# A change to a kernel

A Trainium2 kernel in raw Bass. Each change is traced through the code before it is run; then its result is given, and at the end why.

## The inputs

From the reference program:

~~~python
kernel_name = 'mk_xattn_ffn_d4_seqx_r8_0d60da'
~~~

The reference program's inputs, by name, type and shape:

~~~text
x: float32 [16, 56, 128]
ctx_1024: float32 [16, 1500, 128]
mask_BxS2_bf1: bool [16, 1500]
mask_BxS2_bk0: bool [16, 1500]
L0_xattn_Wq: float32 [128, 128]
L0_xattn_bq: float32 [128]
L0_xattn_Wk: float32 [128, 128]
L0_xattn_bk: float32 [128]
L0_xattn_Wv: float32 [128, 128]
L0_xattn_bv: float32 [128]
L0_xattn_Wo: float32 [128, 128]
L0_xattn_bo: float32 [128]
L0_ffn_W1: float32 [512, 128]
L0_ffn_b1: float32 [512]
L0_ffn_W2: float32 [128, 512]
L0_ffn_b2: float32 [128]
L1_xattn_ln_x_g: float32 [128]
L1_xattn_ln_x_b: float32 [128]
L1_xattn_ln_l_g: float32 [128]
L1_xattn_ln_l_b: float32 [128]
L1_xattn_q_gamma: float32 [64]
L1_xattn_k_gamma: float32 [64]
L1_xattn_W_q: float32 [128, 128]
L1_xattn_W_kv: float32 [128, 256]
L1_xattn_W_out: float32 [128, 128]
L1_xattn_b_out: float32 [128]
L1_ffn_Wg: float32 [128, 8]
L1_ffn_bg: float32 [8]
L1_ffn_W1: float32 [8, 128, 512]
L1_ffn_b1: float32 [8, 512]
L1_ffn_W2: float32 [8, 512, 128]
L1_ffn_b2: float32 [8, 128]
L2_xattn_ln1_s: float32 [128]
L2_xattn_ln1_b: float32 [128]
L2_xattn_lnc_s: float32 [128]
L2_xattn_lnc_b: float32 [128]
L2_xattn_Wq: float32 [128, 1024]
L2_xattn_Wkv: float32 [128, 2048]
L2_xattn_null_kv: float32 [2, 64]
L2_xattn_Wo: float32 [1024, 128]
L2_xattn_lno_s: float32 [128]
L2_xattn_lno_b: float32 [128]
L2_ffn_router_w: float32 [128, 8]
L2_ffn_router_b: float32 [8]
L2_ffn_w1: float32 [8, 128, 256]
L2_ffn_b1: float32 [8, 256]
L2_ffn_w2: float32 [8, 256, 128]
L2_ffn_b2: float32 [8, 128]
L3_xattn_Wq: float32 [128, 128]
L3_xattn_Wk: float32 [128, 128]
L3_xattn_Wv: float32 [128, 128]
L3_xattn_Wo: float32 [128, 128]
L3_xattn_bo: float32 [128]
L3_ffn_W_fc: float32 [512, 128]
L3_ffn_ln_w: float32 [512]
L3_ffn_ln_b: float32 [512]
L3_ffn_W_proj: float32 [128, 512]
~~~

## The kernel

This version passes the check below. Parts that the changes do not touch are left out, as marked.

~~~python
from collections import namedtuple
from contextlib import ExitStack
import concourse.bass as bass
from concourse import mybir
from concourse.alu_op_type import AluOpType as ALU
F32 = mybir.dt.float32
U8 = mybir.dt.uint8
BF16 = mybir.dt.bfloat16
ACT = mybir.ActivationFunctionType
AX = mybir.AxisListType
P = 128
B, Q, S2 = 16, 56, 1500
TOK = B * Q
TT = 2 * Q
NTT = TOK // TT
CH, NCH = 125, 12
HALF = 4 * TT
BANK = 512
FLT_MAX = 3.4028234663852886e38
# ... lines 20 to 35 left out
        sb = lambda name, shape, dt=F32: ctx.enter_context(nc.sbuf_tensor(name, shape, dt))
        self.nc = nc
        self.xT = sb("xT", [P, TOK])
        self.xnT = sb("xnT", [P, TOK])
        self.xn = sb("xn", [TT, NTT, P])
        self.stats = sb("stats", [TT, NTT, 6])
# ... lines 42 to 47 left out
        self.ctx_mv = sb("ctx_mv", [CH, B, NCH, 2])
        self.ident = self.const[:, C_ID:C_ID + P]
    def v(self, name, k=0, rows=P):
        c = Vectors.at[name] + k
        return self.vec[0:rows, c:c + 1]
def semaphores(ctx, nc, prefix, names):
    s = namedtuple("Semaphores", names)(*(nc.alloc_semaphore(name=prefix + n) for n in names.split()))
    ctx.callback(clear_semaphores, nc, list(s))
    return s
# ... lines 57 to 66 left out
LN_SEMS = "ln_tok ln_var ln_rstd ln_norm ln_feat ln_done"
# ... lines 68 to 89 left out
def ln_dve(dve, k, s, ps, link, eps, scale=None, bias=None, feature_major=True, meanwhile=None):
    nc = k.nc
    src = lambda t: ps[0:TT, t // 4, (t % 4) * P:(t % 4 + 1) * P]
# ... lines 93 to 133 left out
        self.last = [x for x in steps if x[1] not in {p[1] for p in prep}]
# ... lines 135 to 140 left out
    def before(self, kind, b, eng=None):
# ... lines 142 to 187 left out
KC = 12
LAST_CHUNK = S2 - P
LAST_TWICE = KC * P - S2
VW = 18
TWO_BF16_MINUS_ONES = -1.0058441162109375
RING = 4
class SmallHeadUnits:
# ... lines 195 to 198 left out
        self.units = list(self.prologue)
# ... lines 200 to 225 left out
    def filled(self, *what):
        return self.place[what] + 1
    def bank(self, *what):
        return 4 + self.place[what] % RING
    def emptied(self, *what):
        i = self.place[what]
        return self.units[i][3], self.count[i]
# ... lines 233 to 235 left out
def attention_16_small_heads(nc, k, name, src, scale, masked, weights=None):
    D, A = "D", "A"
    plan = SmallHeadUnits()
    NM = 1 if masked else 0
    NC = len(COMBOS)
    SROWS = 16 * NC + NM
    ROWS = SROWS + 2
# ... lines 243 to 245 left out
    with ExitStack() as ctx:
        sb = lambda n, shape, dt=F32: ctx.enter_context(nc.sbuf_tensor(name + n, shape, dt))
        PS = ctx.enter_context(nc.psum_tensor(name + "ps", [P, 8, BANK], F32))
# ... lines 249 to 252 left out
        ctx_loaded = (s.ctx_loaded0, s.ctx_loaded1, s.ctx_loaded2)
# ... lines 254 to 259 left out
        QS = sb("query_stack", [ROWS, 4, 4, TT], BF16)
        V = sb("values", [P, 2, KC * 8 * VW + 32 - VW])
        CT = sb("ctxT", [P, 3, S2])
        PT = sb("probsT", [P, 2, KC, 4, TT])
# ... lines 264 to 269 left out
        W = sb("w", [P, 6, P])
# ... lines 271 to 274 left out
        DUP = sb("not_twice", [P, 1])
# ... lines 276 to 278 left out
        if masked:
            MR = sb("mask", [P, 2, S2], U8)
# ... lines 281 to 283 left out
            BP = sb("bias_permuted", [P, 2])
# ... lines 285 to 299 left out
        def wait_emptied(eng, which):
            e, n = which
            eng.wait_ge(s.emptied_a if e == A else s.emptied_d, n)
# ... lines 303 to 313 left out
        def _(sp):
# ... lines 315 to 323 left out
            def stack(h):
                b, u = divmod(h, 2)
                slot = h % 4
                rows = slice(u, P, 2)
# ... lines 328 to 374 left out
        def _(pe):
# ... lines 376 to 391 left out
            def values(h, part):
# ... lines 393 to 542 left out
        def _(act):
            def empty(what, i, j, e):
                bank = plan.bank(what, i, j)
                act.wait_ge(s.filled, plan.filled(what, i, j))
                if what == "S":
                    h, tau = divmod(i, 4)
                    if h >= 2 and tau == 0 and j == 0:
                        act.wait_ge(s.pv_done, 4 * h - 4)
                    ins = nc.scalar.activation(PT[:, h % 2, 4 * j:4 * j + 4, tau, :],
                                               PS[:, bank, 0:HALF].rearrange("p (c n) -> p c n", c=4), ACT.Exp)
                elif what == "K":
                    if i >= 2:
                        act.wait_ge(s.parts_ready, NS * (i - 1))
                    to = KF[:, i % 2, j * 500:(j + 1) * 500]
                    if masked:
                        act.wait_ge(s.bias_ready, 1)
                        ins = nc.scalar.activation(to, PS[:, bank, 0:500], ACT.Identity, bias=BP[:, 1:2])
                    else:
                        ins = nc.scalar.copy(to, PS[:, bank, 0:500])
                elif what == "V":
                    if i >= 2:
                        act.wait_ge(s.pv_done, 8 * i - 8)
                    act.wait_ge(s.ones_ready, 4)
                    at = PS[:, bank, :].rearrange("p (c t n) -> p c t n", c=4, t=8)
                    to = columns(i % 2, slice(4 * j, 4 * j + 4))[:, :, :, 0:16]
                    if j < 2:
                        ins = nc.scalar.copy(to, at)
                    else:
                        act.wait_ge(s.dup_set, 3)
                        nc.scalar.copy(to[:, 0:3], at[:, 0:3])
                        ins = nc.scalar.mul(to[:, 3], at[:, 3], DUP[:])
                elif what == "M":
                    ins = nc.scalar.copy(QS[96:ROWS, i % 4].rearrange("p t n -> p (t n)"), PS[0:2 + NM, bank, 0:HALF])
                ins.then_inc(s.emptied_a, 1)
            def float_mask(b, thirds=range(3)):
                for j in thirds:
# ... lines 579 to 583 left out
                    nc.scalar.copy(MF[:, at], MR[:, b % 2, at]).then_inc(s.mask_float, 1)
            def key_high(b, thirds=range(3)):
                for j in thirds:
                    if masked:
                        act.wait_ge(s.keys_masked, b + 1)
                    else:
                        wait_emptied(act, plan.emptied("K", b, j))
# ... lines 591 to 594 left out
                    nc.scalar.copy(KP[:, b % 2, 0, at], KF[:, b % 2, at]).then_inc(s.hi_ready, 1)
            def copy_sums(h):
                act.wait_ge(s.pv_done, 4 * h + 4)
                if h >= 2:
                    wait_emptied(act, plan.emptied("R", h - 2, 0))
                nc.scalar.copy(OS[:, h % 2, :], PS[:, 3, h % 2 * TT:(h % 2 + 1) * TT]).then_inc(s.os_copied, 1)
            if masked:
                nc.scalar.copy(PI[:].rearrange("p (f t u) -> p f t u", u=2, t=4), halves_inner(k.ident)).then_inc(s.perm_ready, 1)
            act.wait_ge(s.w_loaded, 16)
# ... lines 604 to 606 left out
            nc.scalar.copy(WV[:].rearrange("p (t n) -> p t n", t=8),
                           W[:, 2:4, :].rearrange("p a (g n) -> p (a g) n", n=32)[:, :, 0:16]).then_inc(s.wv_ready, 1)
# ... lines 609 to 614 left out
            if masked:
                for h in range(2):
                    nc.scalar.activation(PS[:, h, 0:HALF], PS[:, h, 0:HALF], ACT.Identity, bias=BP[:, 0:1]).then_inc(s.biased, 1)
            act.wait_ge(s.scale_ready, 1)
            for h in range(2):
                if masked:
                    act.wait_ge(s.biased, h + 1)
                for j in range(2):
                    nc.scalar.mul(query_part(0, h)[:, :, j, :], projected(h), HS[:, j:j + 1]).then_inc(s.q0_ready, 1)
            act.wait_ge(s.parts_ready, 1)
            nc.scalar.copy(KP[:, 0, 1], KF[:, 0, :]).then_inc(s.parts_ready, 1)
            for h in range(2):
                act.wait_ge(s.rest_ready, 2 * h + 2)
                nc.scalar.copy(query_part(1, h), rest[:, h * B // 2:(h + 1) * B // 2]).then_inc(s.q1_ready, 1)
            nc.scalar.copy(IB[:], k.ident[0:TT, 0:TT]).then_inc(s.ident_ready, 1)
# ... lines 630 to 632 left out
            for h in range(2):
                for x in range(2):
                    nc.scalar.mul(WO[:, h, x, :], W[:, 4 + h, :], pair_mask[:, x:x + 1]).then_inc(s.out_w_ready, 1)
# ... lines 636 to 665 left out
        def _(dve):
            link = Chain(dve, s.dve_chain)
            def empty(what, i, j, e):
                bank = plan.bank(what, i, j)
                dve.wait_ge(s.filled, plan.filled(what, i, j))
                if what == "R":
                    link(nc.vector.reciprocal(PS[:, bank, 0:TT], PS[:, bank, 0:TT]))
                    nc.vector.tensor_tensor(Am[:, i % 2, :], OS[:, i % 2, :], PS[:, bank, 0:TT], ALU.mult
                                            ).then_inc(s.emptied_d, 1)
                elif what == "Y":
                    x = k.xT[:, i * Q:(i + 1) * Q]
                    nc.vector.scalar_tensor_tensor(x, PS[:, bank, 0:Q], bout[:], x, ALU.add, ALU.add
                                                   ).then_inc(s.emptied_d, 1)
# ... lines 679 to 695 left out
            if masked:
                dve.wait_ge(s.bias_pe, 1)
                nc.vector.tensor_copy(BP[:], PS[:, 3, 480:482]).then_inc(s.bias_ready, 1)
            nc.vector.tensor_scalar(HS[:], head_mask, scale, None, ALU.mult).then_inc(s.scale_ready, 1)
# ... lines 700 to 727 left out
class RingUnits:
    def __init__(self, units, first_bank, ring):
        self.units, self.first_bank, self.ring = units, first_bank, ring
# ... lines 731 to 736 left out
    def filled(self, *what):
        return self.place[what] + 1
    def bank(self, *what):
        return self.first_bank + self.place[what] % self.ring
    def emptied(self, *what):
        i = self.place[what]
        return self.units[i][3], self.count[i]
    def before(self, *what):
        i = self.place[what] - self.ring
        return (self.units[i][3], self.count[i]) if i >= 0 else None
def latent_units():
    keys = lambda b: [("K", b, j, "D") for j in range(3)]
    turned_keys = lambda b: [("T2", b, j, "ADA"[j]) for j in range(3)]
    units = keys(0) + turned_keys(0) + keys(1)
    for n in range(B):
        if n + 2 < B:
            units += keys(n + 2)
        if n:
# ... lines 755 to 782 stand in the diff
        sp.dma_start(self.MR[:, b % 2, :], self.src["mask_some"][b].partition_broadcast(TT)).then_inc(self.mask_loaded[b % 2], 16)
    def sync(self, sp):
        sp.dma_start(self.W[:], self.src["L1_attn_w"]).then_inc(self.s.w_loaded, 16)
        for b in range(2):
            self.load_raw(sp, b)
            self.load_turned(sp, b)
            self.load_mask(sp, b)
def latent_attention(nc, k, src, ahead):
    name, H, HD = "L1", 2, 64
    KEYS = S2 + Q
    KCOL = KEYS // 4
    REST = S2 - 3 * KCOL
    plan = latent_units()
# ... lines 796 to 804 stand in the diff
        GW = sb("w_scaled", [P, 2, P])
        WF = sb("w_centred", [P, P])
        GV = sb("w_values_scaled", [P, P])
        VT = sb("w_values_turned", [P, P])
        WVO = sb("w_values_out", [P, 2, H, P])
        CEN = sb("centring", [P, P])
        BB = sb("bias_spread", [P, CH])
        BK = sb("key_bias", [CH, P])
        BV = sb("value_bias", [P, 1])
# ... lines 814 to 820 stand in the diff
        MA = sb("maskadd", [TT, 2, KEYS])
        SM = sb("masked", [TT, KEYS])
        PR = sb("probs", [TT, KEYS])
        PT = sb("probsT", [CH, NCH + 1, TT])
        Qd = sb("queries", [P, B, H, Q])
        kT = sb("kT", [P, TOK])
# ... lines 827 to 834 stand in the diff
        ve = sb("ve", [CH, B, NCH])
        rs = sb("rs", [CH, B, NCH])
        ss = sb("ss", [CH, 24])
        rk = sb("rk", [CH, 24])
        ssum = sb("sums", [TT, 2])
# ... lines 840 to 845 stand in the diff
        def wait_emptied(eng, which):
            e, n = which
            eng.wait_ge(s.emptied_a if e == "A" else s.emptied_d, n)
        block = ctx.enter_context(nc.Block())
# ... lines 850 to 863 stand in the diff
                bank = plan.bank(what, b, j)
                if plan.before(what, b, j):
                    wait_emptied(pe, plan.before(what, b, j))
                if what == "K":
                    pe.wait_ge(ctxt_loaded[b % 2], 16 * (b // 2 + 1))
                    if b == 0 and j == 1:
                        pe.wait_ge(s.products_ready, 1)
# ... lines 871 to 873 left out
                elif what == "T2":
                    pe.wait_ge(s.k_normed, b + 1)
                    for i in range(4):
                        last = nc.tensor.transpose(PS[:, bank, i * CH:(i + 1) * CH], KN[:, 4 * j + i, :], k.ident[0:CH, 0:CH])
                elif what == "T3":
                    pe.wait_ge(s.exp_done, b + 1)
                    if j < 3:
                        for i in range(4):
                            c = 4 * j + i
                            last = nc.tensor.transpose(PS[0:CH, bank, i * TT:(i + 1) * TT], PR[:, c * CH:(c + 1) * CH],
                                                       k.ident[0:TT, 0:TT])
                    else:
                        last = nc.tensor.transpose(PS[0:Q, bank, 0:TT], PR[:, S2:KEYS], k.ident[0:TT, 0:TT])
# ... lines 887 to 895 stand in the diff
                    for x in range(2):
                        last = nc.tensor.transpose(PS[:, bank, x * TT:(x + 1) * TT], Z[:, x], k.ident[0:TT, 0:TT])
                elif what == "Y":
                    wait_emptied(pe, plan.emptied("Z", 8 * b + 7, 0))
                    for n in range(2 * H):
                        last = nc.tensor.matmul(PS[:, bank, 0:HALF], WVO[:, n // H, n % H, :],
                                                HT[:, n // H, n % H, b * HALF:(b + 1) * HALF], start=n == 0, stop=n == 2 * H - 1)
                last.then_inc(s.filled, 1)
            def scores(b, parts):
                if 0 in parts:
                    pe.wait_ge(s.max_done if b else s.lat_done, b if b else 1)
                    for j in range(1, 3):
                        wait_emptied(pe, plan.emptied("T2", b, j))
                q = Qd[:, b].rearrange("p h q -> p (h q)")
                for c in parts:
                    last = nc.tensor.matmul(PS[0:TT, c, 0:KCOL if c < 3 else REST], q,
                                            KT[:, c * KCOL:c * KCOL + (KCOL if c < 3 else REST)], start=True, stop=True)
                if 3 in parts:
                    last = nc.tensor.matmul(PS[0:TT, 3, REST:KCOL], q, kT[:, b * Q:(b + 1) * Q], start=True, stop=True)
                    last.then_inc(s.scores_filled, 1)
            ln_pe(pe, k, s, PS, feature_major=False)
            pe.wait_ge(s.fold_in, 1)
# ... lines 918 to 924 stand in the diff
            pe.wait_ge(s.turned_ready, 1)
            for x, values in enumerate((GV, VT)):
                for h in range(H):
# ... lines 928 to 933 stand in the diff
                    last = nc.tensor.matmul(PS[0:TT, 2 * w + t // 4, (t % 4) * P:(t % 4 + 1) * P],
                                            k.xnT[:, t * TT:(t + 1) * TT], W[:, w, :], start=True, stop=True)
                last.then_inc(s.qk_filled, 1)
            for j in range(3):
# ... lines 938 to 945 stand in the diff
            for w in range(2):
                for t in range(NTT):
                    last = nc.tensor.transpose(PS[:, 2 * w + t // 4, (t % 4) * TT:(t % 4 + 1) * TT],
                                               QK[:, w, t, :], k.ident[0:TT, 0:TT])
                last.then_inc(s.qk_turned, 1)
# ... lines 951 to 955 left out
            for n in range(B):
# ... lines 957 to 963 left out
                for j in range(4):
                    unit("T3", n, j)
# ... lines 966 to 968 left out
                if n:
                    unit("Z", n - 1, 0)
                if n + 1 < B:
                    scores(n + 1, range(4))
            unit("O", B - 1, 0)
            unit("Z", B - 1, 0)
            unit("Y", 1, 0)
        @block.gpsimd
# ... lines 977 to 983 stand in the diff
                nc.gpsimd.tensor_tensor(rs[:, b, :], ve[:, b, :], k.half_neg[0:CH, 0:NCH], ALU.pow).then_inc(s.rs_ready, 1)
            def key_norm(b):
                pool.wait_ge(s.ss_ready, b + 1)
                if b:
                    pool.wait_ge(s.k_normed, b)
                nc.gpsimd.tensor_tensor(rk[:], ss[:], k.half_neg[0:CH, 0:24], ALU.pow).then_inc(s.k_rms, 1)
                pool.wait_ge(s.k_rms, b + 1)
                if b:
                    pool.wait_ge(s.filled, plan.filled("T2", b - 1, 2))
                nc.gpsimd.tensor_tensor(by_head(KN[:]), by_head(K[:, b % 2]), rk[:].unsqueeze(2).to_broadcast([CH, 24, HD]),
# ... lines 994 to 996 left out
            pool.wait_ge(s.qk_ss, 1)
            nc.gpsimd.tensor_tensor(rq[:], ssq[:], k.half_neg[0:TT, 0:32], ALU.pow).then_inc(s.qk_rms, 1)
# ... lines 999 to 1008 left out
        def _(act):
            def empty(what, b, j):
                bank = plan.bank(what, b, j)
                act.wait_ge(s.filled, plan.filled(what, b, j))
                if what == "T2":
                    if b:
                        act.wait_ge(s.scores_filled, b)
                    ins = nc.scalar.copy(KT[:, 500 * j:500 * (j + 1)], PS[:, bank, 0:500])
# ... lines 1017 to 1038 stand in the diff
                    act.wait_ge(s.ss_ready, b)
                nc.scalar.activation(SQ[:], K[:, b % 2], ACT.Square).then_inc(s.squares, 1)
            def exp(n):
                act.wait_ge(s.max_done, n + 1)
                if n:
                    act.wait_ge(s.filled, plan.filled("T3", n - 1, 3))
                if n >= 2:
                    act.wait_ge(s.rinv_ready, n - 1)
                nc.scalar.activation(PR[:], SM[:], ACT.Exp, bias=nmax[:, n % 2:n % 2 + 1], scale=-1.0,
                                     accum_out=ssum[:, n % 2:n % 2 + 1]).then_inc(s.exp_done, 1)
            def mask(b):
                act.wait_ge(mask_loaded[b % 2], 16 * (b // 2 + 1))
                if b == 0:
                    act.wait_ge(s.constants, 1)
                if b >= 2:
                    act.wait_ge(s.max_done, b - 1)
                nc.scalar.activation(MA[:, b % 2, 0:S2], MR[:, b % 2, :], ACT.Identity, bias=BIG[0:TT], scale=-FLT_MAX
                                     ).then_inc(s.mask_ready, 1)
            act.wait_ge(s.qk_filled, 2)
            nc.scalar.copy(QK[:, 1].rearrange("p t n -> p (t n)"), PS[0:TT, 2:4, :].rearrange("p a n -> p (a n)")
                           ).then_inc(s.kk_copied, 1)
# ... lines 1060 to 1067 stand in the diff
                last = nc.scalar.copy(VL[:, 4 * n:4 * n + 4, :].rearrange("p a n -> p (a n)"), PS[0:Q, n, :])
            last.then_inc(s.vl_ready, 1)
            mask(0)
# ... lines 1071 to 1106 stand in the diff
                nc.vector.tensor_scalar(ve[:, b, :], k.ctx_mv[:, b, :, 1], 1e-5, None, ALU.add).then_inc(s.stats_ready, 1)
            def empty(what, b, j):
                bank = plan.bank(what, b, j)
# ... lines 1110 to 1120 stand in the diff
                        c = 4 * j + i
                        ins = nc.vector.scalar_tensor_tensor(K[:, b % 2, c, :], PS[0:CH, bank, i * P:(i + 1) * P],
                                                             rs[:, b, c:c + 1], BK[:], ALU.mult, ALU.add)
                elif what == "T2":
                    if b:
                        dve.wait_ge(s.scores_filled, b)
                    ins = nc.vector.tensor_copy(KT[:, 500 * j:500 * (j + 1)], PS[:, bank, 0:500])
                elif what == "T3":
# ... lines 1129 to 1135 stand in the diff
                    for x in range(2):
                        ins = nc.vector.tensor_copy(HT[:, x, :, b * Q:(b + 1) * Q],
# ... lines 1138 to 1144 stand in the diff
                if b:
                    dve.wait_ge(s.k_rms, b)
                link(nc.vector.tensor_reduce(ss[:], by_head(SQ[:]), AX.X, ALU.add))
                nc.vector.tensor_scalar(ss[:], ss[:], 1.0 / HD, 1e-16, ALU.mult, ALU.max).then_inc(s.ss_ready, 1)
            def maximum(b):
# ... lines 1150 to 1155 left out
            def meanwhile(n):
                if n == 0:
                    dve.wait_ge(ahead.s.w_loaded, 16)
                    nc.vector.tensor_scalar(GW[:], W[:, 1:3, :], k.v("L1_xg"), None, ALU.mult)
                    nc.vector.tensor_scalar(CEN[:], k.ident, -1.0 / P, None, ALU.add)
# ... lines 1161 to 1179 stand in the diff
            empty("K", 0, 0)
            empty("K", 0, 1)
            for w in range(2):
                dve.wait_ge(s.qk_squares, w + 1)
                last = nc.vector.tensor_reduce(ssq[:, 16 * w:16 * w + 16], qk_squares[w].rearrange("p (g d) -> p g d", d=HD),
                                               AX.X, ALU.add)
            link(last)
            nc.vector.tensor_scalar(ssq[:], ssq[:], 1.0 / HD, 1e-16, ALU.mult, ALU.max).then_inc(s.qk_ss, 1)
            empty("K", 0, 2)
            key_sums(0)
            stats(1)
            dve.wait_ge(s.qk_rms, 1)
            dve.wait_ge(s.kk_copied, 1)
            nc.vector.tensor_tensor(QK[:].rearrange("p w t (h d) -> p (w t h) d", h=2),
                                    QK[:].rearrange("p w t (h d) -> p (w t h) d", h=2),
                                    rq[:].unsqueeze(2).to_broadcast([TT, 32, HD]), ALU.mult).then_inc(s.qk_scaled, 1)
            dve.wait_ge(s.constants, 1)
            for half in range(2):
                dve.wait_ge(s.qk_turned, 1)
# ... lines 1199 to 1203 left out
            dve.wait_ge(s.qk_turned, 2)
            for half in range(2):
                last = nc.vector.tensor_copy(kT[:, half * HALF:(half + 1) * HALF], PS[:, 2 + half, 0:HALF])
            last.then_inc(s.lat_done, 1)
            empty("T2", 0, 1)
            maximum(0)
            for j in range(3):
                empty("K", 1, j)
            stats(2)
            key_sums(1)
            for n in range(B):
                if n:
                    maximum(n)
                if n + 2 < B:
                    for j in range(3):
# ... lines 1219 to 1224 stand in the diff
                    wait_emptied(dve, plan.emptied("O", n - 2, 0))
# ... lines 1226 to 1238 stand in the diff
NPR = 501
class WideAhead:
    SEMS = "w_loaded rows_loaded products scaled centred summed ve_ready spread"
    def __init__(self, ctx, nc, k, src):
        self.nc, self.k, self.src = nc, k, src
        self.s = semaphores(ctx, nc, "L2a", self.SEMS)
        sb = lambda n, shape, dt=F32: ctx.enter_context(nc.sbuf_tensor("L2" + n, shape, dt))
        H, HD = 16, 64
        self.QZ = sb("qz", [P, B, H * Q])
# ... lines 1248 to 1251 left out
        self.rs = sb("rs", [CH, B, NCH])
        self.W = self.WORK[0:HD].rearrange("p a b n -> p (a b) n").rearrange("p m (h n) -> p m h n", h=H)
        self.products = self.QZ[0:HD].rearrange("p b n -> p (b n)")[:, 0:2 * H * P].rearrange("p (m h n) -> p m h n", m=2, h=H)
    def sync(self, sp):
        s = self.s
        for n in (1, 2, 0, 3):
            sp.dma_start(self.W[:, n], self.src["L2_attn_w"][:, n]).then_inc(s.w_loaded, 16)
# ... lines 1259 to 1261 left out
    def gpsimd(self, pool):
        nc, s = self.nc, self.s
        pool.wait_ge(s.w_loaded, 64)
        pool.wait_ge(s.rows_loaded, 48)
        for n in (1, 2):
            for g in range(4):
# ... lines 1268 to 1270 left out
                nc.gpsimd.tensor_tensor(self.products[:, n - 1, heads], w, row(1), ALU.mult).then_inc(s.products, 1)
                pool.wait_ge(s.products, 4 * n + g - 3)
                nc.gpsimd.tensor_tensor(w, w, row(0), ALU.mult).then_inc(s.scaled, 1)
                pool.wait_ge(s.scaled, 4 * n + g - 3)
                nc.gpsimd.tensor_tensor(w[:, :, 0:P - 1], w[:, :, 0:P - 1], w[:, :, P - 1:P].to_broadcast([64, 4, P - 1]),
                                        ALU.subtract).then_inc(s.centred, 1)
        pool.wait_ge(s.ve_ready, 1)
        for b in range(B):
            nc.gpsimd.tensor_tensor(self.rs[:, b, :], self.rs[:, b, :], self.k.half_neg[0:CH, 0:NCH], ALU.pow).then_inc(s.spread, 1)
    def variances(self):
        self.nc.vector.tensor_scalar(self.rs[:], self.k.ctx_mv[:, :, :, 1], 1e-6, None, ALU.add).then_inc(self.s.ve_ready, 1)
    def vector(self, dve, link, n):
        nc, s = self.nc, self.s
        dve.wait_ge(s.products, 4 * n)
# ... lines 1285 to 1289 left out
class WideHeadUnits:
    def __init__(self):
        self.units = [("K", 0, j, "D") for j in range(3)]
# ... lines 1293 to 1309 left out
    def filled(self, *what):
        return self.place[what] + 1
    def bank(self, *what):
        return 6 + self.place[what] % 2
    def emptied(self, *what):
        i = self.place[what]
        return self.units[i][3], self.count[i]
# ... lines 1317 to 1319 left out
def attention_16_wide_heads(nc, k, src, ahead):
# ... lines 1321 to 1323 left out
    plan = WideHeadUnits()
    with ExitStack() as ctx:
        sb = lambda n, shape, dt=F32: ctx.enter_context(nc.sbuf_tensor(name + n, shape, dt))
        PS = ctx.enter_context(nc.psum_tensor(name + "ps", [P, 8, BANK], F32))
        s = semaphores(ctx, nc, name, LN_SEMS + " folded_q folded_q_ready folded_v folded_v_ready bias_filled bias_ready q_filled q_act q_dve "
# ... lines 1329 to 1331 left out
        s2 = semaphores(ctx, nc, name + "o", LN_SEMS)
        ctx_loaded = (s.ctx_loaded0, s.ctx_loaded1)
        mask_loaded = (s.mask_loaded0, s.mask_loaded1)
        QZ, WORK, W, U, rs = ahead.QZ, ahead.WORK, ahead.W, ahead.U, ahead.rs
        WQK = sb("wqk", [P, H, P])
        WVO = sb("wvo", [P, H, P])
        OB = sb("out_bias", [P, 1])
        BIG = sb("big", [P, 1])
        RAW = sb("raw", [CH, 2, NCH, P])
        V = sb("values", [CH + 1, 2, NCH, P])
        KT = sb("keys", [P, 2, S2 + 1])
        MR = sb("mask", [P, 2, S2], U8)
        MA = sb("maskadd", [P, 2, 3, NPR])
        PT = sb("probsT", [CH + 1, 2, NCH, P])
# ... lines 1346 to 1359 left out
        def wait_emptied(eng, which):
            e, n = which
            eng.wait_ge(s.emptied_a if e == A else s.emptied_d, n)
        def wait_context(eng, b):
            eng.wait_ge(ctx_loaded[b % 2], 16 * (b // 2 + 1))
# ... lines 1365 to 1368 left out
        def _(sp):
            def load_context(b):
                if b >= 2:
                    sp.wait_ge(s.v_ready, 3 * b - 3)
                sp.dma_start(RAW[:, b % 2], src["ctx"][b]).then_inc(ctx_loaded[b % 2], 16)
# ... lines 1374 to 1378 left out
            for u in range(2):
                sp.dma_start(V[CH:CH + 1, u, NCH - 1, :], k.ident[P - 1:P, :]).then_inc(s.null_rows, 16)
            def load_keys(b):
# ... lines 1382 to 1387 left out
                for rows in (slice(0, TT), slice(TT, P - 1)):
                    sp.dma_start(KT[rows, b % 2, 0:S2], src["ctxT"][b][rows]).then_inc(s.key_parts, 16)
# ... lines 1390 to 1531 left out
        def _(act):
            def empty(what, i, j, e):
                bank = plan.bank(what, i, j)
                act.wait_ge(s.filled, plan.filled(what, i, j))
                if what == "T":
                    if i >= 2:
                        act.wait_ge(s.filled, plan.filled("O", i - 2, 0))
                    ins = nc.scalar.copy(PT[:, i % 2, 4 * j:4 * j + 4, :].rearrange("p c n -> p (c n)"), PS[0:CH + 1, bank, :])
                elif what == "O":
                    ins = nc.scalar.copy(tile_rows(i), PS[:, bank, 0:P])
                ins.then_inc(s.emptied_a, 1)
# ... lines 1543 to 1550 left out
            def mask(b):
                wait_mask(act, b)
                if b >= 2:
                    act.wait_ge(s.max_done, RT * (b - 1))
                nc.scalar.activation(MA[:, b % 2, :, 0:500], MR[:, b % 2, :].rearrange("p (c n) -> p c n", c=3), ACT.Identity,
                                     bias=BIG[:], scale=-FLT_MAX).then_inc(s.mask_ready, 1)
# ... lines 1557 to 1585 left out
        def _(dve):
            link = Chain(dve, s.dve_chain)
            def empty(what, i, j, e):
                bank = plan.bank(what, i, j)
                dve.wait_ge(s.filled, plan.filled(what, i, j))
                if what == "T":
                    if i >= 2:
                        dve.wait_ge(s.filled, plan.filled("O", i - 2, 0))
                    ins = nc.vector.tensor_copy(PT[:, i % 2, 4 * j:4 * j + 4, :].rearrange("p c n -> p (c n)"), PS[0:CH + 1, bank, :])
                elif what == "K":
                    n = 500 if j < 2 else NPR
                    ins = nc.vector.tensor_copy(KT[:, i % 2, 500 * j:500 * j + n], PS[:, bank, 0:n])
                ins.then_inc(s.emptied_d, 1)
            def normalise(b, j):
                if j == 0:
                    wait_context(dve, b)
                    if b >= 2:
                        dve.wait_ge(s.filled, plan.filled("O", RT * (b - 1) - 1, 0))
                for c in range(4 * j, 4 * j + 4):
                    last = nc.vector.tensor_scalar(V[0:CH, b % 2, c, 0:P - 1], RAW[:, b % 2, c, 0:P - 1],
                                                   k.ctx_mv[:, b, c, 0:1], rs[:, b, c:c + 1], ALU.subtract, ALU.mult)
                last.then_inc(s.v_ready, 1)
# ... lines 1608 to 1616 left out
            def scale(m):
# ... lines 1618 to 1656 left out
class WeightsAhead:
    def __init__(self, ctx, nc, src, name, bias=None):
        self.nc, self.src, self.name, self.bias = nc, src, name, bias
        self.loaded, = semaphores(ctx, nc, name + "w", "loaded")
        self.W = ctx.enter_context(nc.sbuf_tensor(name + "w", [P, 2, 512], F32))
# ... lines 1662 to 1672 left out
def bitlinear_ffn(nc, k, src, weights, ahead=None):
    F, NF = 512, 4
    name = "L0f"
    with ExitStack() as ctx:
        sb = lambda n, shape, dt=F32: ctx.enter_context(nc.sbuf_tensor(name + n, shape, dt))
# ... lines 1678 to 1681 left out
        W, b1 = weights.W, weights.b
# ... lines 1683 to 1864 left out
def mixture_ffn(nc, k, src, name, NF, normalise, ahead=None):
    E = 8
    G = 72
    with ExitStack() as ctx:
        sb = lambda n, shape, dt=F32: ctx.enter_context(nc.sbuf_tensor(name + "f" + n, shape, dt))
# ... lines 1870 to 1873 left out
        w_loaded = (s.w_loaded0, s.w_loaded1)
# ... lines 1875 to 1896 left out
        bank = lambda h, c: (h * NF + c) % 4
# ... lines 1898 to 1932 left out
        def _(pe):
# ... lines 1934 to 1958 left out
            def out_bias():
# ... lines 1960 to 2001 left out
        def _(act):
            def up(e, h):
                for c in range(NF):
                    act.wait_ge(s.h_filled, 2 * NF * e + h * NF + c + 1)
                    nc.scalar.activation(hT[:, c, half(h)], ps[:, bank(h, c), 0:HALF], ACT.Relu,
                                         bias=k.v(name + "_b1", NF * e + c)).then_inc(s.h_act, 1)
# ... lines 2008 to 2033 left out
        def _(dve):
# ... lines 2035 to 2076 left out
            def out_bias():
# ... lines 2078 to 2114 left out
def ternary_ffn(nc, k, src, weights):
    F, NF = 512, 4
    name = "L3f"
    with ExitStack() as ctx:
        sb = lambda n, shape, dt=F32: ctx.enter_context(nc.sbuf_tensor(name + n, shape, dt))
# ... lines 2120 to 2122 left out
        W = weights.W
# ... lines 2124 to 2126 left out
        st = sb("st", [TT, NTT, 6])
# ... lines 2128 to 2178 left out
        def _(act):
# ... lines 2180 to 2187 left out
            for n in range(0, 2 * NF, 2):
                h, c = divmod(n, NF)
                act.wait_ge(s.turned, n + 1)
                nc.scalar.activation(hT[:, c, h * HALF:(h + 1) * HALF], ps[:, n % 2, 0:HALF], ACT.Identity,
                                     bias=k.v("L3_lnb", c), scale=k.v("L3_lnw", c)).then_inc(s.hT_act, 1)
        @block.vector
        def _(dve):
# ... lines 2195 to 2207 left out
            def statistics(h):
                for t in range(4 * h, 4 * h + 4):
                    dve.wait_ge(s.gelu_done, t + 1)
                    last = nc.vector.bn_stats(st[:, t, :], G[:, t, :])
                link(last)
                for t in range(4 * h, 4 * h + 4):
                    last = nc.vector.bn_aggr(mv[:, t, :], st[:, t, :])
                link(last)
                nc.vector.tensor_scalar(mv[:, 4 * h:4 * h + 4, 1], mv[:, 4 * h:4 * h + 4, 1], 1e-5, None,
                                        ALU.add).then_inc(s.var_ready, 1)
            def normalise(h):
                dve.wait_ge(s.rstd_ready, h + 1)
                for t in range(4 * h, 4 * h + 4):
                    last = nc.vector.tensor_scalar(G[:, t, :], G[:, t, :], mv[:, t, 0:1], rstd[:, t:t + 1],
                                                   ALU.subtract, ALU.mult)
                last.then_inc(s.norm_ready, 1)
# ... lines 2224 to 2262 left out
def build(nc, src, out, stages):
    with ExitStack() as ctx:
        k = Core(ctx, nc)
        load(nc, k, src)
        if "L0a" in stages:
            with ExitStack() as both:
                weights = WeightsAhead(both, nc, src, "L0_ffn", "L0_ffn_b1")
                attention_16_small_heads(nc, k, "L0", src, 8 ** -0.5, True, weights)
                if "L0f" in stages:
                    with ExitStack() as next_two:
                        ahead = LatentAhead(next_two, nc, src)
# ... lines 2274 to 2276 left out
        if "L1f" in stages:
            with ExitStack() as both:
                ahead = WideAhead(both, nc, k, src)
# ... lines 2280 to 2359 left out
def kernel(**inputs):
# ... lines 2361 to 2365 left out
    arrays, src = {}, {}
    for name, a in lay_out(inputs, _np).items():
        arrays["in_" + name] = a
        src[name] = nc.dram_tensor("in_" + name, a.shape, _mybir.dt.from_np(a.dtype), kind="ExternalInput").ap()
# ... lines 2370 to 2373 left out
~~~

## The check

Each version is built for the chip and then run in the instruction-level simulator with its race detector on. The run must end, and the outputs must be finite and agree with the reference within bounds. A version can fail by a data race, a semaphore race, a deadlock, NaN or inf, wrong values, a read of memory that it has not written, or a refusal by the build. The simulator fills memory that was never written with NaN and refuses most reads of bytes that still belong to an earlier tile. The race detector takes semaphore waits and drains, with what follows from them, as order. Queue order serves between TensorE's matmuls and transposes, except in the row-tile case below; on another engine it does not order a compute instruction's write after an earlier compute instruction's read, whatever the distance. It also counts as data races, when nothing orders them, two engines on one PSUM bank and 32-partition quadrant, reads included; two matmuls from different row tiles of one tiling mode into one bank and quadrant; and two Pool instructions in which different Q7 cores both read or both write the same 16 partitions, the cores being counted from each operand's start partition. A wait on an engine's compute instruction covers its earlier compute instructions. Most reads of SBUF or PSUM bytes last written under another tensor's name are refused, padding included.

## Change 1, to the kernel above

~~~diff
--- before.py
+++ after.py
@@ -755,28 +755,29 @@
             units += [("O", n - 1, 0, "A")]
         if n == B // 2 + 1:
             units += [("Y", 0, 0, "D")]
-        units += [("T3", n, j, "AAAD"[j]) for j in range(4)]
+        units += [("T3", n, j, "ADAD"[j]) for j in range(4)]
         if n + 1 < B:
             units += turned_keys(n + 1)
         if n:
             units += [("Z", n - 1, 0, "D")]
     return RingUnits(units + [("O", B - 1, 0, "A"), ("Z", B - 1, 0, "D"), ("Y", 1, 0, "D")], 4, 4)
 class LatentAhead:
-    SEMS = "w_loaded ctx_loaded0 ctx_loaded1 ctx_loaded2 ctxt_loaded0 ctxt_loaded1 mask_loaded0 mask_loaded1"
+    SEMS = "w_loaded ctx_loaded0 ctx_loaded1 ctx_loaded2 ctx_loaded3 ctx_loaded4 ctx_loaded5 ctxt_loaded0 ctxt_loaded1 mask_loaded0 mask_loaded1"
     def __init__(self, ctx, nc, src):
         self.nc, self.src = nc, src
         self.s = semaphores(ctx, nc, "L1a", self.SEMS)
         sb = lambda n, shape, dt=F32: ctx.enter_context(nc.sbuf_tensor("L1" + n, shape, dt))
         self.W = sb("w", [P, 4, P])
-        self.RAW = sb("raw", [CH, 3, NCH, P])
+        self.RAW = sb("raw", [CH, 6, NCH, P])
         self.CT = sb("rawT", [P, 2, S2])
         self.MR = sb("mask", [TT, 2, S2], U8)
-        self.ctx_loaded = (self.s.ctx_loaded0, self.s.ctx_loaded1, self.s.ctx_loaded2)
+        self.ctx_loaded = (self.s.ctx_loaded0, self.s.ctx_loaded1, self.s.ctx_loaded2,
+                           self.s.ctx_loaded3, self.s.ctx_loaded4, self.s.ctx_loaded5)
         self.ctxt_loaded = (self.s.ctxt_loaded0, self.s.ctxt_loaded1)
         self.mask_loaded = (self.s.mask_loaded0, self.s.mask_loaded1)
     def load_raw(self, sp, b):
         for rows in (slice(0, TT), slice(TT, CH)):
-            sp.dma_start(self.RAW[rows, b % 3], self.src["ctx"][b][rows]).then_inc(self.ctx_loaded[b % 3], 16)
+            sp.dma_start(self.RAW[rows, b % 6], self.src["ctx"][b][rows]).then_inc(self.ctx_loaded[b % 6], 16)
     def load_turned(self, sp, b):
         sp.dma_start(self.CT[:, b % 2, :], self.src["ctxT"][b]).then_inc(self.ctxt_loaded[b % 2], 16)
     def load_mask(self, sp, b):
@@ -796,9 +797,9 @@
     with ExitStack() as ctx:
         sb = lambda n, shape, dt=F32: ctx.enter_context(nc.sbuf_tensor(name + n, shape, dt))
         PS = ctx.enter_context(nc.psum_tensor(name + "ps", [P, 8, BANK], F32))
-        s = semaphores(ctx, nc, name, LN_SEMS + " fold_in folded turned_ready products products_ready "
+        s = semaphores(ctx, nc, name, LN_SEMS + " fold_in folded turned_ready products products_ready bias_filled xm_ready bias_ready "
                        "constants stats_ready rs_ready filled emptied_a emptied_d squares ss_ready k_rms k_normed "
-                       "qk_filled qk_copied kk_copied qk_squares qk_ss qk_rms qk_scaled qk_turned lat_v vl_ready lat_done nm_ready v_ready "
+                       "qk_filled qk_copied kk_copied qk_squares qk_ss qk_rms qk_scaled qk_turned lat_v vl_ready lat_done "
                        "mask_ready scores_filled max_done exp_done rinv_ready dve_chain")
         ctx_loaded, ctxt_loaded, mask_loaded = ahead.ctx_loaded, ahead.ctxt_loaded, ahead.mask_loaded
         W, RAW, CT, MR = ahead.W, ahead.RAW, ahead.CT, ahead.MR
@@ -814,7 +815,6 @@
         BIG = sb("big", [P, 1])
         QG = sb("query_gain", [P, 1])
         K = sb("keys", [CH, 2, NCH, P])
-        V = sb("values", [CH, 3, NCH, P])
         SQ = sb("sq", [CH, NCH, P])
         KN = sb("kn", [CH, NCH, P])
         KT = sb("keysT", [P, S2])
@@ -827,8 +827,8 @@
         VL = sb("v_latents", [Q, B, P])
         QK = sb("qk", [TT, 2, NTT, P])
         Z = sb("z", [TT, 2, P])
+        OB = sb("out_bias", [P, 1])
         HT = sb("heads_out", [P, 2, H, TOK])
-        nm = sb("neg_mean", [CH, 2, NCH])
         ssq = sb("ssq", [TT, 32])
         rq = sb("rq", [TT, 32])
         st = sb("st", [CH, NCH, 6])
@@ -840,6 +840,7 @@
         nmax = sb("negmax", [TT, 2])
         rinv = sb("rinv", [TT, 2])
         qk_squares = (PT[0:TT].rearrange("p c n -> p (c n)")[:, 0:NTT * P], PR[:, 0:NTT * P])
+        XM = KT[:, 0:TOK]
         by_head = lambda ap: ap.rearrange("p c (h d) -> p (c h) d", h=H)
         banks = lambda ap: ap.rearrange("p (c n) -> p c n", c=4)
         chunk = lambda b, c: CT[:, b % 2, c * CH:(c + 1) * CH]
@@ -850,14 +851,16 @@
         @block.sync
         def _(sp):
             ahead.load_raw(sp, 2)
+            ahead.load_raw(sp, 3)
             for b in range(2, B):
                 sp.wait_ge(s.filled, plan.filled("K", b - 2, 2))
                 ahead.load_turned(sp, b)
                 sp.wait_ge(s.mask_ready, b - 1)
                 ahead.load_mask(sp, b)
-                if b + 1 < B:
-                    sp.wait_ge(s.v_ready, 3 * (b - 1))
-                    ahead.load_raw(sp, b + 1)
+                if b + 2 < B:
+                    if b >= 4:
+                        sp.wait_ge(s.filled, plan.filled("O", b - 4, 0))
+                    ahead.load_raw(sp, b + 2)
         @block.tensor
         def _(pe):
             def unit(what, b, j):
@@ -887,9 +890,10 @@
                 elif what == "O":
                     wait_emptied(pe, plan.emptied("T3", b, 2))
                     wait_emptied(pe, plan.emptied("T3", b, 3))
-                    pe.wait_ge(s.v_ready, 3 * b + 3)
+                    pe.wait_ge(ctx_loaded[b % 6], 32 * (b // 6 + 1))
+                    wait_emptied(pe, plan.emptied("T3", b, 1))
                     for c in range(NCH):
-                        nc.tensor.matmul(PS[0:TT, bank, 0:P], PT[:, c, :], V[:, b % 3, c, :], start=c == 0, stop=c == NCH - 1)
+                        nc.tensor.matmul(PS[0:TT, bank, 0:P], PT[:, c, :], RAW[:, b % 6, c, :], start=c == 0, stop=c == NCH - 1)
                     last = nc.tensor.matmul(PS[0:TT, bank, P:2 * P], PT[0:Q, NCH, :], VL[:, b, :], start=True, stop=True)
                 elif what == "Z":
                     wait_emptied(pe, plan.emptied("O", b, 0))
@@ -918,7 +922,7 @@
             nc.tensor.matmul(PS[:, 7, 0:P], CEN[:], GW[:, 0], start=True, stop=True)
             nc.tensor.matmul(PS[0:CH, 7, P:2 * P], BB[:], W[:, 1, :], start=True, stop=True)
             nc.tensor.matmul(PS[:, 5, 2 * P:2 * P + 1], W[:, 2, :], k.v("L1_xb"), start=True, stop=True)
-            nc.tensor.transpose(PS[:, 7, 2 * P:3 * P], GW[:, 1], k.ident)
+            nc.tensor.matmul(PS[:, 7, 2 * P:3 * P], GW[:, 1], CEN[:], start=True, stop=True)
             last = nc.tensor.transpose(PS[:, 7, 3 * P:4 * P], W[:, 2, :], k.ident)
             last.then_inc(s.folded, 1)
             ln_turn(pe, k, s, PS)
@@ -928,6 +932,7 @@
                     rows = slice(h * HD, (h + 1) * HD)
                     last = nc.tensor.matmul(PS[:, 5 + h, x * P:(x + 1) * P], values[rows], W[rows, 3, :], start=True, stop=True)
             last.then_inc(s.products, 1)
+            nc.tensor.matmul(PS[:, 5, 2 * P + 1:2 * P + 2], W[:, 3, :], BV[:], start=True, stop=True).then_inc(s.bias_filled, 1)
             pe.wait_ge(s.ln_done, 2)
             for w in range(2):
                 for t in range(NTT):
@@ -938,8 +943,9 @@
                 unit("K", 0, j)
             pe.wait_ge(s.qk_copied, 1)
             pe.wait_ge(s.kk_copied, 1)
+            pe.wait_ge(s.xm_ready, 1)
             for b in range(B):
-                last = nc.tensor.transpose(PS[0:Q, b // 4, (b % 4) * P:(b % 4 + 1) * P], k.xnT[:, b * Q:(b + 1) * Q], k.ident)
+                last = nc.tensor.transpose(PS[0:Q, b // 4, (b % 4) * P:(b % 4 + 1) * P], XM[:, b * Q:(b + 1) * Q], k.ident)
             last.then_inc(s.lat_v, 1)
             pe.wait_ge(s.vl_ready, 1)
             pe.wait_ge(s.qk_scaled, 1)
@@ -977,7 +983,6 @@
         def _(pool):
             nc.gpsimd.memset(BIG[:], FLT_MAX)
             nc.gpsimd.memset(MA[:, :, S2:KEYS], 0.0)
-            nc.gpsimd.memset(V[:, :, :, P - 1:P], 1.0)
             nc.gpsimd.memset(Qd[:], 0.0).then_inc(s.constants, 1)
             def deviations(b):
                 pool.wait_ge(s.stats_ready, b + 1)
@@ -1017,22 +1022,16 @@
                 elif what == "T3":
                     if b:
                         act.wait_ge(s.filled, plan.filled("O", b - 1, 0))
-                    ins = nc.scalar.copy(PT[:, 4 * j:4 * j + 4, :].rearrange("p c n -> p (c n)"), PS[0:CH, bank, 0:4 * TT])
+                    act.wait_ge(s.rs_ready, b + 1)
+                    for i in range(4):
+                        c = 4 * j + i
+                        ins = nc.scalar.mul(PT[:, c, :], PS[0:CH, bank, i * TT:(i + 1) * TT], rs[:, b, c:c + 1])
                 elif what == "O":
                     act.wait_ge(s.rinv_ready, b + 1)
                     if b:
                         act.wait_ge(s.filled, plan.filled("Z", b - 1, 0))
                     ins = nc.scalar.mul(Z[:].rearrange("p x n -> p (x n)"), PS[0:TT, bank, 0:2 * P], rinv[:, b % 2:b % 2 + 1])
                 ins.then_inc(s.emptied_a, 1)
-            def normalise(b, j):
-                if j == 0:
-                    act.wait_ge(s.nm_ready, b + 1)
-                    if b >= 3:
-                        act.wait_ge(s.filled, plan.filled("O", b - 3, 0))
-                for c in range(4 * j, 4 * j + 4):
-                    last = nc.scalar.activation(V[:, b % 3, c, 0:P - 1], RAW[:, b % 3, c, 0:P - 1], ACT.Identity,
-                                                bias=nm[:, b % 2, c:c + 1], scale=rs[:, b, c:c + 1])
-                last.then_inc(s.v_ready, 1)
             def squares(b):
                 wait_emptied(act, plan.emptied("K", b, 2))
                 if b:
@@ -1060,8 +1059,6 @@
             for w in range(2):
                 act.wait_ge(s.kk_copied if w else s.qk_copied, 1)
                 nc.scalar.activation(qk_squares[w], QK[:, w].rearrange("p t n -> p (t n)"), ACT.Square).then_inc(s.qk_squares, 1)
-            for j in range(3):
-                normalise(0, j)
             squares(0)
             act.wait_ge(s.lat_v, 1)
             for n in range(4):
@@ -1071,36 +1068,35 @@
             empty("T2", 0, 0)
             empty("T2", 0, 2)
             mask(1)
-            normalise(1, 0)
             exp(0)
-            normalise(1, 1)
-            normalise(1, 2)
             squares(1)
             for n in range(B):
                 if n:
                     exp(n)
+                if n + 2 < B:
+                    mask(n + 2)
+                if n:
                     empty("O", n - 1, 0)
-                if n + 2 < B:
-                    squares(n + 2)
                 empty("T3", n, 0)
-                empty("T3", n, 1)
                 empty("T3", n, 2)
                 if n + 1 < B:
                     empty("T2", n + 1, 0)
                     empty("T2", n + 1, 2)
                 if n + 2 < B:
-                    for j in range(3):
-                        normalise(n + 2, j)
-                    mask(n + 2)
+                    squares(n + 2)
             empty("O", B - 1, 0)
         @block.vector
         def _(dve):
             link = Chain(dve, s.dve_chain)
             def stats(b):
-                dve.wait_ge(ctx_loaded[b % 3], 32 * (b // 3 + 1))
-                for c in range(NCH):
-                    last = nc.vector.bn_stats(st[:, c, :], RAW[:, b % 3, c, :])
+                statistics(b, range(NCH))
+                aggregate(b)
+            def statistics(b, chunks):
+                dve.wait_ge(ctx_loaded[b % 6], 32 * (b // 6 + 1))
+                for c in chunks:
+                    last = nc.vector.bn_stats(st[:, c, :], RAW[:, b % 6, c, :])
                 link(last)
+            def aggregate(b):
                 for c in range(NCH):
                     last = nc.vector.bn_aggr(k.ctx_mv[:, b, c, :], st[:, c, :])
                 link(last)
@@ -1110,11 +1106,6 @@
                 dve.wait_ge(s.filled, plan.filled(what, b, j))
                 if what == "K":
                     dve.wait_ge(s.rs_ready, b + 1)
-                    if j == 0:
-                        if b >= 2:
-                            dve.wait_ge(s.v_ready, 3 * b - 3)
-                        nc.vector.scalar_tensor_tensor(nm[:, b % 2, :], k.ctx_mv[:, b, :, 0], -1.0, rs[:, b, :], ALU.mult, ALU.mult
-                                                       ).then_inc(s.nm_ready, 1)
                     if b >= 2:
                         dve.wait_ge(s.k_normed, b - 1)
                     for i in range(4):
@@ -1129,7 +1120,9 @@
                     if b:
                         dve.wait_ge(s.filled, plan.filled("O", b - 1, 0))
                     if j < 3:
-                        ins = nc.vector.tensor_copy(PT[:, 4 * j:4 * j + 4, :].rearrange("p c n -> p (c n)"), PS[0:CH, bank, 0:4 * TT])
+                        ins = nc.vector.tensor_tensor(PT[:, 4 * j:4 * j + 4, :],
+                                                      PS[0:CH, bank, 0:4 * TT].rearrange("p (c n) -> p c n", c=4),
+                                                      rs[:, b, 4 * j:4 * j + 4].unsqueeze(2).to_broadcast([CH, 4, TT]), ALU.mult)
                     else:
                         ins = nc.vector.tensor_copy(PT[0:Q, NCH, :], PS[0:Q, bank, 0:TT])
                 elif what == "Z":
@@ -1138,7 +1131,7 @@
                                                     PS[:, bank, x * TT:(x + 1) * TT].rearrange("p (h q) -> p h q", h=H))
                 elif what == "Y":
                     x = k.xT[:, b * HALF:(b + 1) * HALF]
-                    ins = nc.vector.scalar_tensor_tensor(x, PS[:, bank, 0:HALF], k.v("L1_bout"), x, ALU.add, ALU.add)
+                    ins = nc.vector.scalar_tensor_tensor(x, PS[:, bank, 0:HALF], OB[:], x, ALU.add, ALU.add)
                 ins.then_inc(s.emptied_d, 1)
             def key_sums(b):
                 dve.wait_ge(s.squares, b + 1)
@@ -1161,19 +1154,21 @@
                     nc.vector.tensor_scalar(BB[:], k.ones[:, 0:CH], k.v("L1_xb"), None, ALU.mult).then_inc(s.fold_in, 1)
                 else:
                     dve.wait_ge(s.folded, 1)
-                    link(nc.vector.tensor_copy(BV[:], PS[:, 7, 3 * P - 1:3 * P]))
                     nc.vector.tensor_copy(WF[:], PS[:, 7, 0:P])
                     nc.vector.tensor_copy(BK[:], PS[0:CH, 7, P:2 * P])
-                    nc.vector.tensor_copy(VT[:], PS[:, 7, 3 * P:4 * P])
-                    nc.vector.tensor_copy(GV[:, P - 1:P], PS[:, 5, 2 * P:2 * P + 1])
-                    nc.vector.tensor_scalar(GV[:, 0:P - 1], PS[:, 7, 2 * P:3 * P - 1], BV[:], None, ALU.subtract).then_inc(s.turned_ready, 1)
+                    nc.vector.tensor_copy(BV[:], PS[:, 5, 2 * P:2 * P + 1])
+                    nc.vector.tensor_copy(GV[:], PS[:, 7, 2 * P:3 * P])
+                    nc.vector.tensor_copy(VT[:], PS[:, 7, 3 * P:4 * P]).then_inc(s.turned_ready, 1)
                     link(nc.vector.tensor_tensor(QG[:], k.v("L1_qg"), k.v("L1_kg"), ALU.mult))
             ln_dve(dve, k, s, PS, link, [1e-5, 1e-5], k.v("L1_lg"), k.v("L1_lb"), meanwhile=meanwhile)
             dve.wait_ge(s.ln_done, 2)
+            nc.vector.tensor_scalar(XM, k.xnT[:], k.v("L1_xb"), None, ALU.subtract).then_inc(s.xm_ready, 1)
             stats(0)
             dve.wait_ge(s.qk_filled, 1)
             nc.vector.tensor_copy(QK[:, 0].rearrange("p t n -> p (t n)"), PS[0:TT, 0:2, :].rearrange("p a n -> p (a n)")
                                   ).then_inc(s.qk_copied, 1)
+            dve.wait_ge(s.bias_filled, 1)
+            nc.vector.tensor_scalar(OB[:], PS[:, 5, 2 * P + 1:2 * P + 2], k.v("L1_bout"), None, ALU.add).then_inc(s.bias_ready, 1)
             dve.wait_ge(s.products, 1)
             nc.vector.tensor_copy(WVO[:].rearrange("p x h n -> p h x n"),
                                   PS[:, 5:7, 0:2 * P].rearrange("p h (x n) -> p h x n", x=2)).then_inc(s.products_ready, 1)
@@ -1219,6 +1214,9 @@
                         empty("K", n + 2, j)
                 if n == B // 2 + 1:
                     empty("Y", 0, 0)
+                if n and n + 4 < B:
+                    statistics(n + 4, range(4))
+                empty("T3", n, 1)
                 empty("T3", n, 3)
                 dve.wait_ge(s.exp_done, n + 1)
                 if n >= 2:
@@ -1226,13 +1224,16 @@
                 nc.vector.reciprocal(rinv[:, n % 2:n % 2 + 1], ssum[:, n % 2:n % 2 + 1]).then_inc(s.rinv_ready, 1)
                 if n + 1 < B:
                     empty("T2", n + 1, 1)
+                if n:
+                    empty("Z", n - 1, 0)
                 if n + 2 < B:
                     key_sums(n + 2)
-                if n:
-                    empty("Z", n - 1, 0)
-                for b in ([3, 4] if n == 0 else [n + 4]):
-                    if b < B:
-                        stats(b)
+                if n == 0:
+                    stats(3)
+                    stats(4)
+                elif n + 4 < B:
+                    statistics(n + 4, range(4, NCH))
+                    aggregate(n + 4)
             empty("Z", B - 1, 0)
             empty("Y", 1, 0)
 RT = 7
~~~

### Trace

1. The hunks, in diff order.
- T3 engines change from "AAAD" to "ADAD".
- RAW grows from 3 to 6 slots, with six ctx_loaded semaphores.
- Semaphores bias_filled, xm_ready and bias_ready are added; nm_ready and v_ready go.
- V and nm go; OB [P,1] and the alias XM = KT[:, 0:TOK] come.
- SP loads raw b+2, gated on O(b-4).
- PE unit O multiplies RAW and waits on ctx_loaded.
- PE folding: GV comes from CEN, a bias matmul goes into bank 5, and the latent transposes read XM.
- The Pool memset of V goes.
- ACT: T3 is scaled by rs, normalise goes, and the loop is reordered.
- DVE: stats is split, nm goes, T3 is scaled, Y uses OB, folding and XM change, and the loop is reordered.

2. Algebra. Is the result still the same? Before, V held (x-mean)*rs with a final column of 1.0, and GV's last column carried W2^T xb. Now PT for context chunks is p*rs, and the product with RAW gives the sum of p*rs*x. `matmul(PS[:, 7, 2 * P:3 * P], GW[:, 1], CEN[:])` gives GW^T(I-1/P), the centred weight turned, so the mean drops out. The xb term used to reach context keys only, and latent values used xn. Now latents use xn-xb and every key gets xb. The probabilities sum to 1 after rinv, because ssum runs over all of PR. Hence the constant is W3^T(W2^T xb), which OB adds to bout. The denominators come from PR, before the rs scaling. The values agree.

3. Layout. PT[p,c] is key c*125+p, rs is [CH,B,NCH] and RAW is [CH,slot,NCH,P], the same index V had. T3 j=1 covers chunks 4 to 7 with rs[:, b, 4:8], and its shapes are [125,4,112] on both sides. ACT multiplies [125,112] by a [125,1] scale. The DVE form has one PSUM input, which the Trainium skill's PSUM page allows.

4. Do both engines empty the ring in plan order? The plan at n is K(n+2,0..2), O(n-1) A, perhaps Y, T3 A D A D, T2(n+1) A D A, Z(n-1) D. ACT does O, T3 0, T3 2, T2 0, T2 2. DVE does K, Y, T3 1, T3 3, T2 1, Z. The emptied counts match on both. O waits for T3 2 (which covers 0), T3 3 and T3 1.

5. RAW slots. Raw 0 and 1 are loaded ahead, and 2 and 3 at L1's start. The loop loads 4 at b=2 and 5 at b=3, both into fresh slots. At b=4 raw 6 goes to slot 0 after filled of O(0). A middle trip, b=8, loads raw 10 into slot 4 after O(4), the last PE reader of raw 4. At b=13 raw 15 goes to slot 3 after O(9). Is bn_stats, the other reader, also finished? O(9) needs T3(9), ACT's T3 waits rs_ready 10, Pool waits stats_ready 10, and that increment follows link on the aggregate. The chain is complete.

6. ctx_loaded counts: each load adds 32. O(15) waits slot 3 for 32*3=96, from raws 3, 9 and 15. Can a later load meet an earlier wait? Raw b+6 is issued only after O(b), so both waits for raw b have passed. No semaphore race.

7. Does SP form a cycle? DVE at n needs raw n+4, loaded at SP trip n+2, which needs K(n,2), mask(n) and O(n-2). For n=2 that is K(2,2), mask(2) at ACT n=0, and O(0) at PE trip 1; all are earlier. At n=0 raw 4 needs only mask(0) and K(0,2). ACT's mask(n+2) before O(n-1) needs load_mask(n+2). SP issues it after mask(n) and K(n,2), and after trip n+1's wait on O(n-3). max_done n+1 is already required by exp(n). No cycle.

8. Loop moves. squares(n+2) now follows T2 on ACT, and key_sums(n+2) follows Z on DVE. T2(n+1) needs k_normed n+2, which rests on key_sums(n+1) one trip earlier. Z(n-1) needs O(n-1), emptied earlier in ACT's trip. SQ reuse keeps its ss_ready wait. K slot reuse waits k_normed, which follows squares through ss_ready.

9. Split stats. `statistics(n + 4, range(4))` rewrites st after the previous aggregate. Is that write after read ordered? aggregate ends its reads with link(last), and both statistics halves end with link. Raw 5 at n=1 through raw 15 at n=11 are all aggregated; n=12 and later do none. rs for K(n+2) still arrives in time.

10. rs readers: ACT waits rs_ready b+1; DVE did so in K(b). PT overwrites wait for filled O(b-1). On the first trip PT held qk_squares. DVE's reduce is linked, and its result leads to qk_scaled and T2 before T3(0).

11. Removed normalise: its nm_ready, v_ready and O(b-3) waits guarded V and RAW only. The SP and K lines that used them went too. `ctx_mv` is still written for the later layer.

12. XM in KT. DVE writes it after ln_done 2, PE waits xm_ready, and transposes 16 by 56 columns. KT is next written by ACT T2(0,0), after lat_v. DVE's T2(0,1) overwrites columns 500 to 999. Does it follow PE's XM reads? Its wait on filled follows the T2 unit, which needs KN and lands after the K units. The exact call is in left-out lines 951 to 955, after lat_v in the queue, and a PE wait covers earlier PE work. XM is a view, so the name is unchanged.

13. Bank 5. The W2^T xb column is read into BV before turned_ready, whose last DVE instruction covers it. Products follow, with head 0 rows in bank 5 and head 1 rows in bank 6. The bias matmul uses all 128 rows into column 257. Is that a row-tile clash? The check names different row tiles of one tiling mode; this is the full-array mode against 64-row tiles, and its bytes are disjoint. BV is ready by turned_ready. DVE waits bias_filled, reads, then copies products; K(0,1), the next writer of bank 5, waits products_ready, issued after OB on DVE. No collision.

14. GV no longer depends on BV, so the removed link is not needed. OB is read by Y much later, after DVE increments that PE waited on.

15. Space: in L1, RAW gains 3*12*128*4=18432 bytes and V loses 18432; nm's 96 go and OB adds a few. In L0f the extra 18432 stands alone; the total cannot be formed, but L1's phase already held that much alongside far larger buffers.

16. No fault is found. The riskiest new access is the RAW slot overwrite beside PE and DVE readers, closed by `sp.wait_ge(s.filled, plan.filled("O", b - 4, 0))`; next is the bias matmul in bank 5. The forecast is a pass.

Verdict before the run: it passes the check (chance of passing: 86 in 100).

### Result

The version passed the check. It also gave the right result on a Trainium2 chip.

## Why change 1 passed

A near version failed with a semaphore race:

~~~text
SemaphoreRace: DVE (I-11569) waits for semaphore $103 L1actx_loaded0 >= 32, which can be met by SP (I-8849) (incremented it to 16), SP (I-8850) (incremented it to 32) and also by SP (I-9251) (incremented it to 48), SP (I-9252) (incremented it to 64): on hardware the wait may pass after either.
~~~

From that version to this one:

~~~diff
--- before.py
+++ after.py
@@ -763,5 +763,5 @@
     return RingUnits(units + [("O", B - 1, 0, "A"), ("Z", B - 1, 0, "D"), ("Y", 1, 0, "D")], 4, 4)
 class LatentAhead:
-    SEMS = "w_loaded ctx_loaded0 ctx_loaded1 ctx_loaded2 ctxt_loaded0 ctxt_loaded1 mask_loaded0 mask_loaded1"
+    SEMS = "w_loaded ctx_loaded0 ctx_loaded1 ctx_loaded2 ctx_loaded3 ctx_loaded4 ctx_loaded5 ctxt_loaded0 ctxt_loaded1 mask_loaded0 mask_loaded1"
     def __init__(self, ctx, nc, src):
         self.nc, self.src = nc, src
@@ -772,10 +772,11 @@
         self.CT = sb("rawT", [P, 2, S2])
         self.MR = sb("mask", [TT, 2, S2], U8)
-        self.ctx_loaded = (self.s.ctx_loaded0, self.s.ctx_loaded1, self.s.ctx_loaded2)
+        self.ctx_loaded = (self.s.ctx_loaded0, self.s.ctx_loaded1, self.s.ctx_loaded2,
+                           self.s.ctx_loaded3, self.s.ctx_loaded4, self.s.ctx_loaded5)
         self.ctxt_loaded = (self.s.ctxt_loaded0, self.s.ctxt_loaded1)
         self.mask_loaded = (self.s.mask_loaded0, self.s.mask_loaded1)
     def load_raw(self, sp, b):
         for rows in (slice(0, TT), slice(TT, CH)):
-            sp.dma_start(self.RAW[rows, b % 6], self.src["ctx"][b][rows]).then_inc(self.ctx_loaded[b % 3], 16)
+            sp.dma_start(self.RAW[rows, b % 6], self.src["ctx"][b][rows]).then_inc(self.ctx_loaded[b % 6], 16)
     def load_turned(self, sp, b):
         sp.dma_start(self.CT[:, b % 2, :], self.src["ctxT"][b]).then_inc(self.ctxt_loaded[b % 2], 16)
@@ -890,5 +891,5 @@
                     wait_emptied(pe, plan.emptied("T3", b, 2))
                     wait_emptied(pe, plan.emptied("T3", b, 3))
-                    pe.wait_ge(ctx_loaded[b % 3], 32 * (b // 3 + 1))
+                    pe.wait_ge(ctx_loaded[b % 6], 32 * (b // 6 + 1))
                     wait_emptied(pe, plan.emptied("T3", b, 1))
                     for c in range(NCH):
@@ -1092,5 +1093,5 @@
                 aggregate(b)
             def statistics(b, chunks):
-                dve.wait_ge(ctx_loaded[b % 3], 32 * (b // 3 + 1))
+                dve.wait_ge(ctx_loaded[b % 6], 32 * (b // 6 + 1))
                 for c in chunks:
                     last = nc.vector.bn_stats(st[:, c, :], RAW[:, b % 6, c, :])
~~~

The easiest place to break is the count of raw loads per semaphore. With six `RAW` slots, SP may run up to six batches ahead. Raw 3 is loaded at the start of the block by `ahead.load_raw(sp, 3)` with no wait on any reader of raw 0.

The near version already had six slots, but it still incremented `ctx_loaded[b % 3]`. Raws 0 and 3 therefore shared `ctx_loaded0`. The message shows this: DVE's wait for `L1actx_loaded0 >= 32` could be met by the increments to 16 and 32, likely the two halves of raw 0, and also by those to 48 and 64, likely raw 3.

The DMA page of the Trainium skill states the same rule: one semaphore per in-flight slot, because a later DMA's early engine completions can fill the count of an earlier one.

In this version the line `.then_inc(self.ctx_loaded[b % 6], 16)` gives each slot its own semaphore, and both readers wait with `32 * (b // 6 + 1)`. The next load on a slot, raw b+6, is issued only after `sp.wait_ge(s.filled, plan.filled("O", b - 4, 0))`. O(b) itself waits on the raw load and, through T3, `rs_ready` and `stats_ready`, follows the statistics of b.

The trace in hindsight. The forecast was right. Steps 5 and 6 decided it: raw b+6 is issued only after O(b), so both waits for raw b have passed. The counts hold when redone: raws 3, 9 and 15 give 96 on slot 3, and raw 10 goes to slot 4 behind O(4).
Step 11's "V and RAW only" leaves out `nm`, which `nm_ready` and the `v_ready` wait in K guarded; `nm` went as well, so nothing is lost.
Step 15's "L1's phase already held that much" is true, since the old L1 kept 18432 bytes of V; the step itself says L0f grows by 18432 and that the total cannot be formed. The build's acceptance settles that space doubt.
Step 12 rested on left-out lines for the order of T2(0,1) after the `XM` reads, though the printed `dve.wait_ge(s.qk_turned, 2)` before `empty("T2", 0, 1)` gives it, since PE increments `qk_turned` after those reads; step 13's row-tile doubt was closed by its own reading of the check. The clean run settles both for the simulator.

To carry over. When a DMA ring is deepened so that loads run further ahead, check that each in-flight slot has its own semaphore, or that each later load on a shared one is ordered after the earlier waits or after the increments that they count, with the modulus and count matched at the increment and at every wait, and that the slot's next load is issued only after the last read of the previous one.
